# A change to a kernel

A Trainium2 kernel in raw Bass. Each change is traced through the code before it is run; then its result is given, and at the end why.

## The inputs

The reference program's inputs, by name, type and shape:

~~~text
L0_attn_x: float32 [4, 512, 512]
L0_attn_Wq: float32 [512, 512]
L0_attn_bq: float32 [512]
L0_attn_Wk: float32 [512, 512]
L0_attn_bk: float32 [512]
L0_attn_Wv: float32 [512, 512]
L0_attn_bv: float32 [512]
L0_attn_Wo: float32 [512, 512]
L0_attn_bo: float32 [512]
L0_ffn_SU_ug: float32 [512]
L0_ffn_SU_dp: float32 [2048]
L0_ffn_Wscale_ug: float32 [4096]
L0_ffn_Wscale_dp: float32 [512]
L0_ffn_W_up: float32 [2048, 512]
L0_ffn_W_gate: float32 [2048, 512]
L0_ffn_W_down: float32 [512, 2048]
L0_c: float32 [4, 512]
L0_wmod: float32 [512, 3072]
~~~

## The kernel

This version passes the check below. Parts that the changes do not touch are left out, as marked.

~~~python
from contextlib import ExitStack
import numpy as np
import concourse.bass as bass
from concourse import mybir
F32 = mybir.dt.float32
F32R = mybir.dt.float32r
ALU = mybir.AluOpType
ACT = mybir.ActivationFunctionType
AX = mybir.AxisListType
P = 128
B = 4
T = 512
H = 512
NT = T // P
KB = H // P
# ... lines 16 to 18 left out
G = NH // HG
# ... lines 20 to 23 left out
EB = IB // NE
# ... lines 25 to 35 left out
def rope_tables():
    inv = (np.float32(1.0) / np.float32(ROPE_BASE) ** (np.arange(0, HS, 2, dtype=np.float32) / np.float32(HS)))
    ang = np.arange(T, dtype=np.float32)[None, :] * inv.astype(np.float32)[:, None]
    cos, sin = np.cos(ang), np.sin(ang)
    c = np.repeat(cos, 2, axis=0)
    s = np.stack([-sin, sin], axis=1).reshape(HS, T)
# ... lines 42 to 47 left out
def build_program(nc, a, stop=4):
    ctx = ExitStack()
    def sem(name):
        return ctx.enter_context(nc.semaphore(name))
    def dram(name, shape):
        return nc.dram_tensor(name, shape, F32, kind="Internal").ap()
    with ctx:
        out_gate_d = dram("out_gate_d", (B, H))
        attn_d = dram("attn_d", (B, G, P, T))
# ... lines 57 to 59 left out
        def keep(name, shape, dt=F32):
            return ctx.enter_context(nc.sbuf_tensor(name, shape, dt))
        ident = keep("ident", [P, P])
        had = keep("had", [P, P], F32R)
# ... lines 64 to 66 left out
        neg_half = keep("neg_half", [P, NT])
        bank = [ctx.enter_context(nc.psum_tensor(f"bank{i}", [P, 512], F32)) for i in range(8)]
        pair_w = [keep(f"pair_w_{part}", [P, KB, H], F32R) for part in ("hi", "lo")]
        pair_x = [keep(f"pair_x_{part}", [P, KB, T], F32R) for part in ("hi", "lo")]
# ... lines 71 to 76 left out
        pair_o = [nc.alloc_sbuf_tensor_at(f"pair_o_{part}", [P, KB, T], F32R, offset=arena_at + i * KB * T * 4)
                  for i, part in enumerate(("hi", "lo"))]
        gab = keep("gab", [P, 4, H])
        stage_attention(nc, a, sem, bank, dict(
            ident=ident, had=had, cols=cols, modc=modc, ffn_scale=ffn_scale, neg_half=neg_half,
            mod_acc=mod_acc, attn_d=attn_d, wd_d=wd_d, out_gate_d=out_gate_d, tile_a=tile_a, tile_b=tile_b,
            pair_w=pair_w, pair_x=pair_x, arena=arena, pair_o=pair_o, gab=gab, ga_d=ga_d, x1_d=x1_d))
        if stop >= 3:
            h2_hi = keep("h2_hi", [P, KB, B * T], F32R)
            h2_lo = keep("h2_lo", [P, KB, B * T], F32R)
# ... lines 87 to 89 left out
            tensors = dict(
                ident=ident, had=had, cols=cols, modc=modc, neg_half=neg_half, attn_d=attn_d, mod_acc=mod_acc,
                out_gate_d=out_gate_d, x1_d=x1_d, wd_d=wd_d, ffn_scale=ffn_scale, h2_hi=h2_hi, h2_lo=h2_lo,
# ... lines 93 to 95 left out
            stage_tail(nc, a, sem, bank, tensors)
# ... lines 97 to 101 left out
def stage_attention(nc, a, sem, bank, t):
    ctx = ExitStack()
    with ctx:
        def sb(name, shape, dt=F32):
            return ctx.enter_context(nc.sbuf_tensor(name, shape, dt))
        w_hi, w_lo = ([t["pair_w"][part]] + [sb(f"w{n}_{name}", [P, KB, H], F32R) for n in "kv"]
                      for part, name in enumerate(("hi", "lo")))
        rope = [sb(f"rope_{n}", [P, T]) for n in ("cos", "sin")]
        xt = t["tile_a"]
        stats = sb("stats", [P, NT, 6])
        mean_var = sb("mean_var", [P, NT, 2])
        var_eps = sb("var_eps", [P, NT])
        rstd = sb("rstd", [P, NT])
        ht_f = sb("ht_f", [P, 2, T])
        ht = (t["pair_x"], t["pair_o"])
        qk_raw = sb("qk_raw", [P, 2, T])
        qk_swap = sb("qk_swap", [P, 2, T])
        qk_rot = sb("qk_rot", [P, 2, 2, T])
        bv_wide = sb("bv_wide", [P, H])
        v_sb = t["arena"][:, 2 * NT:4 * NT, :].rearrange("p (i t) n -> p i t n", i=2)
        probs = sb("probs", [P, HG, T])
        probs_t = [sb(f"probs_t{pair}", [P, HG, 2 * (pair + 1), 2 * P]) for pair in range(2)]
        neg_max = sb("neg_max", [P, 2, U])
        row_sum = sb("row_sum", [P, 2, U])
        row_inv = sb("row_inv", [P, U])
        inv_wide = sb("inv_wide", [P, NT, HG, HS])
        inv_t = sb("inv_t", [P, T])
        attn_out = sb("attn_out", [P, 2, T])
        rows = sb("rows", [P, P])
        had_raw = sb("had_raw", [P, P])
        silu_c = sb("silu_c", [P, KB, HS])
        mod_w = t["tile_b"]
        wdn = sb("wdn", [P, 2, INTER])
# ... lines 135 to 141 left out
        s_bank, turn_bank, pr, vo = bank[0:HG], bank[HG:HG + 2], bank[6], bank[7]
        names = ("w_loaded0 w_loaded1 w_loaded2 head_loaded0 head_loaded1 tables_loaded w_split_hi w_split_lo v_split head_hi head_lo x_loaded stats_done aggr_done "
# ... lines 144 to 151 left out
                 "wd_loaded wd_stored butterfly act_passed dve_passed pool_passed")
# ... lines 153 to 228 left out
        def _(sp):
# ... lines 230 to 235 left out
            for i, table in enumerate(("cos", "sin")):
                sp.dma_start(rope[i][:], a[table]).then_inc(s["tables_loaded"], 16)
# ... lines 238 to 240 left out
            sp.dma_start(had_raw[:], a["had"]).then_inc(s["had_loaded"], 16)
# ... lines 242 to 265 left out
            for m in range(M):
# ... lines 267 to 300 left out
                if m % 3 == 2 and m < 3 * KB:
                    k = m // 3
                    sp.wait_ge(s["butterfly"], (k + 1) * FLIES)
# ... lines 304 to 318 left out
        def _(pe):
            def project(kind, m, lo, hi):
                w, b = "qkvo".index(kind), m // G
                cs = slice(m % G * P, (m % G + 1) * P)
# ... lines 323 to 327 left out
                if lo == 0:
                    if (kind, m) == ("q", 1):
                        pe.wait_ge(s["qk_free"], qk_freed("q", 0))
                    elif kind == "q" and m and m + 1 < M:
                        pe.wait_ge(s["v_free"], m + 2)
                    elif kind == "q" and m:
                        pe.wait_ge(s["qk_free"], qk_freed("k", m - 1))
                    elif (kind, m) == ("k", M - 1):
                        pe.wait_ge(s["o_free"], 1)
                    elif kind == "o" and m < 2:
                        pe.wait_ge(s["qk_free"], qk_freed("qk"[m], M - 1))
                    elif kind == "o" and m < 6:
                        pe.wait_ge(s["o_free"], m)
                    elif kind == "o":
                        pe.wait_ge(s["exp_done"], M * U)
                    elif kind == "k" and m:
                        pe.wait_ge(s["qk_free"], qk_freed("q", m))
                    elif (kind, m) == ("v", 1):
                        pe.wait_ge(s["qk_free"], qk_freed("k", 1))
                    elif (kind, m) == ("v", 3):
                        pe.wait_ge(s["v_free"], 2)
                    elif (kind, m) == ("v", 2):
                        pe.wait_ge(s["v_free"], 1)
                    elif kind == "v" and m:
# ... lines 352 to 354 left out
                    elif kind in "qk" and m == 0:
                        pe.wait_ge(s["head_lo"], w + 1)
                    elif kind in "qk" and m == 1:
                        pe.wait_ge(s["w_split_lo"], w + 1)
                    elif (kind, m) == ("v", 0):
                        pe.wait_ge(s["v_split"], 1)
                for i in range(lo, hi):
# ... lines 362 to 368 left out
                    lhs, rhs = (h[:, kb, cs], wt[:, kb, :]) if kind in "vo" else (wt[:, kb, cs], h[:, kb, :])
# ... lines 370 to 492 left out
        def _(act):
# ... lines 494 to 507 left out
            nc.scalar.activation(silu_c[:, :, 0:B], s_bank[0][:, R_C:R_N].rearrange("p (b k) -> p k b", b=B),
                                 ACT.Silu).then_inc(s["silu_done"], 1)
            nc.scalar.activation(inv_t[:, 0:NT], t["neg_half"][:], ACT.Exp)
# ... lines 511 to 550 left out
            def evac_turn(m, q):
                if (m, q) in NORM_AT:
                    evac_norm(*NORM_AT[m, q])
                elif (m, q) in MOD_AT:
# ... lines 555 to 612 left out
        def _(dve):
# ... lines 614 to 626 left out
            def norm_aggregate(b):
# ... lines 628 to 631 left out
                nc.vector.tensor_scalar(var_eps[:], mean_var[:, :, 1], EPS, None, ALU.add).then_inc(s["vareps_done"], 1)
# ... lines 633 to 657 left out
            def add_v_bias(n):
# ... lines 659 to 661 left out
                nc.vector.tensor_tensor(v_sb[:, n // NT % 2, n % NT, :], (vo if n in (0, 2) else pr)[:], bv_wide[:],
                                        ALU.add).then_inc(s["v_free"], 1)
# ... lines 664 to 673 left out
            def normalize_output(m):
# ... lines 675 to 678 left out
                elif m >= 2:
                    dve.wait_ge(s[f"attn_stored{m % 2}"], m // 2 * 16)
                nc.vector.tensor_tensor(attn_out[:, m % 2, :], vo[:], inv_t[:], ALU.mult).then_inc(s["vo_free"], 1)
            def add_mod(b):
                dve.wait_ge(s["turn_free"], turned("mod", b) + 2)
                dve.wait_ge(s["mod_added"], b + 1)
                nc.vector.tensor_tensor(t["mod_acc"][:], ht_f[:, 1, :], t["mod_acc"][:], ALU.add).then_inc(s["mod_added"], 1)
            def gates(part):
# ... lines 687 to 694 left out
                else:
                    dve.wait_ge(s["gate_chain"], 3)
                    nc.vector.scalar_tensor_tensor(out=sign, in0=sign, scalar=-1.0, in1=size,
                                                   op0=ALU.add, op1=ALU.mult).then_inc(s["gate_chain"], 1)
# ... lines 699 to 727 left out
            def add_output(i):
# ... lines 729 to 731 left out
                nc.vector.tensor_tensor(x, x, ht_f[:, i % 2, :], ALU.add).then_inc(s["o_added"], 1)
            nc.vector.memset(t["neg_half"][:], -0.5).then_inc(s["c_zero"], 1)
# ... lines 734 to 749 left out
            nc.vector.tensor_scalar(t["modc"][:, 1, :, :], scale, 1.0, None, ALU.add).then_inc(s["modc_done"], 1)
# ... lines 751 to 760 left out
            for which in range(2):
# ... lines 762 to 765 left out
                nc.vector.tensor_tensor(qk_rot[:, 0, which, :], qk_rot[:, 0, which, :], qk_swap[:, which, :],
                                        ALU.add).then_inc(s["rotated"], 1)
            split_lo(1)
            def constants():
                dve.wait_ge(s["had_loaded"], 16)
                nc.vector.tensor_copy(t["had"][:], had_raw[:])
# ... lines 772 to 889 left out
        def _(pool):
# ... lines 891 to 894 left out
            def power(b):
                pool.wait_ge(s["vareps_done"], b + 1)
                nc.gpsimd.tensor_tensor(rstd[:], var_eps[:], t["neg_half"][:], ALU.pow).then_inc(s["rstd_done"], 1)
# ... lines 898 to 903 left out
            def rope_add(m, which):
                pool.wait_ge(s["sin_done"], 2 * m + which + 1)
                pool.wait_ge(s["cos_done"], 2 * m + which + 1)
                nc.gpsimd.tensor_tensor(qk_rot[:, m % 2, which, :], qk_rot[:, m % 2, which, :], qk_swap[:, which, :],
                                        ALU.add).then_inc(s["rotated"], 1)
# ... lines 909 to 918 left out
            def add_bias(i):
# ... lines 920 to 923 left out
                nc.gpsimd.tensor_tensor(x, x, gab[:, 2 * (i // NT) + 1, :], ALU.add).then_inc(s["x_ready"], 1)
# ... lines 925 to 931 left out
            def fly(b, i):
# ... lines 933 to 935 left out
                else:
                    pool.wait_ge(s["butterfly"], b * FLIES + level * FLY_PIECES)
# ... lines 938 to 942 left out
                nc.gpsimd.tensor_tensor(w[:, ms, op, ns], v[:, ms, 0, ns], v[:, ms, 1, ns],
                                        (ALU.add, ALU.subtract)[op]).then_inc(s["butterfly"], 1)
# ... lines 945 to 975 left out
                    for kb in POOL_WO.get((m, q), ()):
                        split_wo_lo(kb)
                    for of, kb in POOL_OT.get((m, q), ()):
                        split_ot_lo(of, kb)
                    for i in POOL_X.get((m, q), ()):
                        add_bias(i)
            for h in range(HG):
                mask(M * U - HG + h)
            split_ot_lo(3, 2)
            for kb in range(KB):
                split_ot_lo(2, kb)
def weight_step(nc, t, wd_t, j, out):
    if j < 2 * EB:
        which, ib = divmod(j, EB)
        for kb in range(KB):
            ins = nc.tensor.transpose(out[:, kb * P:(kb + 1) * P], t["raw_ug"][:, which, ib, kb * P:(kb + 1) * P],
                                      t["ident"][:])
    elif j % 2 == 0:
        ib = j // 2 - EB
        for ht in range(KB):
            ins = nc.tensor.transpose(out[:, ht * P:(ht + 1) * P], t["raw_dn"][:, ht, ib * P:(ib + 1) * P], t["ident"][:])
    else:
        for i, part in enumerate(wd_t):
            ins = nc.tensor.matmul(out[:], t["had"][:], part, start=i == 0, stop=i == 1)
    return ins
def weight_parts(wd_t, slot, j):
    if j < 2 * EB:
        which, ib = divmod(j, EB)
        return [w[:, which, :, ib * P:(ib + 1) * P] for w in slot[0:2]]
    if j % 2 == 0:
        return wd_t
    return [w[:, j // 2 - EB, :] for w in slot[2:4]]
def weight_source(j, out):
    return out[:].rearrange("p (k n) -> p k n", k=KB) if j < 2 * EB else out[:]
def slice_rows(a, t):
    return (a["L0_ffn_W_up"].rearrange("(e i p) h -> e p i h", i=EB, p=P),
            a["L0_ffn_W_gate"].rearrange("(e i p) h -> e p i h", i=EB, p=P),
            t["wd_d"].rearrange("k p (e n) -> e p k n", n=EB * P))
def stage_tail(nc, a, sem, bank, t):
    ctx = ExitStack()
    with ctx:
        def sb(name, shape, dt=F32):
            return ctx.enter_context(nc.sbuf_tensor(name, shape, dt))
        wo_hi, wo_lo = t["pair_x"]
        ot_parts = {2: t["pair_o"], 3: t["pair_w"]}
        wd_t = [t["wd_t_hi"][:], nc.alloc_sbuf_tensor_at("wd_t_lo", [P, H], F32R, offset=t["mod_acc_at"])[:]]
        gab = t["gab"]
        act_f = sb("act_f", [P, 2, T])
        gated = act_f
        z_at = nc.sbuf_base
# ... lines 1026 to 1031 stand in the diff
        rstd = sb("rstd2", [P, B, NT])
        shift = sb("shift2", [P, B, NT])
        z = (z_even, t["arena"][:, 0:NT, :]) * 2
        z2 = (t["tile_b"][:], t["arena"][:, NT:2 * NT, :], t["tile_a"][:], t["arena"][:, NT:2 * NT, :])
        ACC_AT = (2, 3, 1, 0)
        def acc(b, tt):
            return t["arena"][:, ACC_AT[b] * NT + tt, :]
        def acc_of(b):
            return t["arena"][:, ACC_AT[b] * NT:(ACC_AT[b] + 1) * NT, :]
        slots = [t["slot0"], [w[:].rearrange("p a n -> p (a n)").rearrange("p (w k n) -> p w k n", w=2, k=KB)
                              for w in t["pair_w"]] + wdn1]
        act_hi, act_lo = (x[:].rearrange("p (a i) t -> p a i t", a=2) for x in t["pair_x"])
        out_gate, last_y = (gab[:, 2 * i:2 * i + 2, :] for i in range(2))
# ... lines 1045 to 1053 stand in the diff
            if n < 0:
                return bank[4 + i % 2], i - 2
            return bank[4 + n % 3], i - 3 if n > 2 else (i - 2, i - 2, -1)[n]
        names = ("x3_loaded gab_loaded x_ready o_psum o_free o_added "
                 "stats_done aggr_done vareps_done rstd_done shift_done normed tr_psum tr_free "
                 "x1_stored1 x1_stored2 x1_stored3 fly1 fly2 h_psum hi_done h_free "
                 "modc_psum modc_chain ug0_loaded dn0_loaded prep0_psum prep0_hi prep0_lo "
                 "ug_loaded dn_loaded turned prep_psum prep_hi prep_lo g_psum u_psum silu_done "
                 "act_done act_hi_done act_split y_psum acc_done og_loaded0 og_loaded1 x1_loaded0 x1_loaded1 "
                 "acc_gated acc_based out_done out_stored act_passed")
        s = {n: sem("c_" + n) for n in names.split()}
        block = ctx.enter_context(nc.Block())
        SB, CB = (slice(n * HS, n * HS + B) for n in (1, 2))
        BE = B * EB
        LAST = NE - 1
        fs = t["ffn_scale"]
        x_by_batch = a["L0_attn_x"].rearrange("b (t p) h -> b p t h", p=P)
        x1_by_batch = t["x1_d"].rearrange("b t p h -> b p t h")
        out_by_batch = a["out"].rearrange("b (t p) h -> b p t h", p=P)
        up_blocks, gate_blocks = (a[n].rearrange("(e j i) (k a c) -> e a i k j c", e=NE, i=SQ, k=KB, a=QD)
                                  for n in ("L0_ffn_W_up", "L0_ffn_W_gate"))
        down_blocks = t["wd_d"].rearrange("k (f i) (e g a c) -> e a g i k f c", i=SQ, e=NE, g=EB, a=QD)
        raw_ug = t["raw_ug"][:].rearrange("p w i n -> p w (i n)").rearrange("p w (k j c) -> p w k j c", k=KB, c=SQ)
        raw_dn = t["raw_dn"][:].rearrange("p k n -> p (k n)").rearrange("p (g k f c) -> p g k f c", g=EB, k=KB, c=SQ)
        JB = P // SQ
        def o_tile(i):
            return (i // NT - 2) * NT + i % NT
        def turn_source(j):
            if j < 2 * EB:
                which, ib = divmod(j, EB)
                return raw_ug[:, which, :, ib * JB:(ib + 1) * JB, :]
            return raw_dn[:, j // 2 - EB, :, :, :]
        def turn_number(e, j):
            return (e - 1) * 3 * EB + (j if j < 2 * EB else EB + j // 2)
        def is_turned(j):
            return j < 2 * EB or j % 2 == 0
        def step_source(e, j):
            if not is_turned(j):
                return prep_bank[:]
            out = turned[:, turn_number(e, j) % 2, :]
            return out.rearrange("p (k n) -> p k n", k=KB) if j < 2 * EB else out
        def steps_at(e, j):
            if e == LAST:
                return ()
            return ((), (), (0,), (1,), (2,), (3, 4), (5, 6), (7,))[j] if e == 0 else (j,)
        def order():
            for e in range(NE):
                for j in range(BE):
                    downs = []
                    if e == 0:
                        downs = {4: [0], 5: [1], 6: [2]}.get(j, [])
                    elif j % EB == 0:
# ... lines 1106 to 1131 left out
                if i == 14:
                    sp.wait_ge(s["prep0_psum"], 2 * EB)
                    load(1)
                sp.wait_ge(s["o_added"], o_tile(i) + 1)
                sp.dma_start(t["x1_d"][b, tt], x_home(t, b)[:, tt, :]).then_inc(s[f"x1_stored{b}"], 16)
            for b in range(2):
                sp.dma_start(out_gate[:, b, :], t["out_gate_d"][b].partition_broadcast(P)).then_inc(s[f"og_loaded{b}"], 16)
            for b in (2, 3):
                sp.wait_ge(s[f"x1_stored{b}"], 16 * NT)
            sp.wait_ge(s["prep0_psum"], WEIGHT_STEPS - 1)
            load_down(1)
            sp.wait_ge(s["h_psum"], 3 * KB)
            sp.dma_start(x1[0][:], x1_by_batch[0]).then_inc(s["x1_loaded0"], 16)
            for e in range(2, NE):
                sp.wait_ge(s["turned"], turn_number(e - 1, 2 * EB - 1) + 1)
                load(e)
                sp.wait_ge(s["turned"], turn_number(e, 0))
                load_down(e)
            sp.wait_ge(s["prep_lo"], LAST * WEIGHT_STEPS)
            sp.dma_start(x1[1][:], x1_by_batch[1]).then_inc(s["x1_loaded1"], 16)
            for b in range(1, B):
                sp.wait_ge(s["acc_based"], b * NT)
                if b + 1 < B:
                    sp.dma_start(x1[(b + 1) % 2][:], x1_by_batch[b + 1]).then_inc(s[f"x1_loaded{(b + 1) % 2}"], 16)
                sp.wait_ge(s["out_done"], b * NT)
                sp.dma_start(out_by_batch[b - 1], acc_of(b - 1)).then_inc(s["out_stored"], 16)
                if b + 1 < B:
                    sp.dma_start(out_gate[:, (b + 1) % 2, :], t["out_gate_d"][b + 1].partition_broadcast(P)).then_inc(
                        s[f"og_loaded{(b + 1) % 2}"], 16)
            for tt in range(NT):
                sp.wait_ge(s["out_done"], (B - 1) * NT + tt + 1)
                sp.dma_start(out_by_batch[B - 1][:, tt, :], acc(B - 1, tt)).then_inc(s["out_stored"], 16)
            sp.wait_ge(s["out_stored"], 16 * (B - 1 + NT))
        @block.tensor
        def _(pe):
            def output(i):
                b, tt = divmod(i, NT)
                hi, lo = ot_parts[b]
                ts = slice(tt * P, (tt + 1) * P)
                n = o_tile(i)
                if n >= 2:
                    pe.wait_ge(s["o_free"], n - 1)
                for kb in range(KB):
                    for part, (ot_, wo_) in enumerate(((hi, wo_hi), (lo, wo_hi), (hi, wo_lo))):
                        ins = nc.tensor.matmul(o_bank[n % 2][:], ot_[:, kb, ts], wo_[:, kb, :],
                                               start=kb == 0 and part == 0, stop=kb == KB - 1 and part == 2)
                ins.then_inc(s["o_psum"], 1)
            def transposes(b):
                for kb in range(KB):
# ... lines 1181 to 1187 stand in the diff
                            pe.wait_ge(s["normed"], b * NT + tt + 1)
                        ins = nc.tensor.transpose(t_bank[n % 2][:, tt * P:(tt + 1) * P],
# ... lines 1190 to 1210 stand in the diff
                        pe.wait_ge(s["prep0_lo"], j if j % 2 else j - 1)
                    if j >= 2 * EB:
                        pe.wait_ge(s["silu_done"], j - 2 * EB + 1)
                    weight_step(nc, t, wd_t, j, prep0_bank[j]).then_inc(s["prep0_psum"], 1)
            def up_gate(e, j):
                b, ib = divmod(j, EB)
                i = e * BE + j
                hi, lo = slots[e % 2][0:2]
                if e == 0 and ib == 0:
                    pe.wait_ge(s["h_free"], (b + 1) * KB)
                if e == 0 and j < EB:
                    pe.wait_ge(s["o_free"], 2 * NT - 1 + j)
                if (e, j) == (0, 0):
                    pe.wait_ge(s["prep0_lo"], 2 * EB)
                if e == 0 and EB <= j < 3 * EB:
                    pe.wait_ge(s["prep0_lo"], EB + j + 1)
                pe.wait_ge(s["act_done"], i + 1)
                for which, bk, done in ((1, g_bank, "g_psum"), (0, u_bank, "u_psum")):
                    for kb in range(KB):
                        for n, (w, h) in enumerate(((hi, t["h2_hi"]), (hi, t["h2_lo"]), (lo, t["h2_hi"]))):
                            ins = nc.tensor.matmul(bk[ib % 2][:], w[:, which, kb, ib * P:(ib + 1) * P],
                                                   h[:, kb, b * T:(b + 1) * T], start=kb == 0 and n == 0,
                                                   stop=kb == KB - 1 and n == 2)
                    ins.then_inc(s[done], 1)
            def down(n_):
                e, b = divmod(n_, B)
                half = b % 2
                hi, lo = slots[e % 2][2:4]
                pe.wait_ge(s["act_split"], n_ * EB + EB + 2)
                if e:
                    pe.wait_ge(s["prep_lo"], e * WEIGHT_STEPS)
                elif b == 0:
                    pe.wait_ge(s["h_free"], B * KB)
                for tt in range(NT):
                    ts = slice(tt * P, (tt + 1) * P)
                    out, last = y_place(n_ * NT + tt)
                    if last >= 0:
                        pe.wait_ge(s["acc_done"], last + 1)
                    for ib in range(EB):
                        for n, (x, w) in enumerate(((act_hi, hi), (act_lo, hi), (act_hi, lo))):
                            ins = nc.tensor.matmul(out[:], x[:, half, ib, ts], w[:, ib, :],
                                                   start=ib == 0 and n == 0, stop=ib == EB - 1 and n == 2)
                    ins.then_inc(s["y_psum"], 1)
            def prep(e, j):
                if is_turned(j):
                    return
                pe.wait_ge(s["prep_lo"], (e - 1) * WEIGHT_STEPS + j)
                weight_step(nc, t, wd_t, j, prep_bank).then_inc(s["prep_psum"], 1)
            for out, rs in zip(modc_bank, (SB, CB)):
                for kb in range(KB):
                    ins = nc.tensor.transpose(out[:, kb * B:(kb + 1) * B], t["mod_acc"][rs, kb * P:(kb + 1) * P],
                                              t["ident"][rs, rs])
                ins.then_inc(s["modc_psum"], 1)
            for i in range(8, 11):
# ... lines 1265 to 1273 stand in the diff
            output(15)
            for e, j, downs in order():
                if e and j == 0:
                    pe.wait_ge(s["prep_lo"], (e - 1) * WEIGHT_STEPS + 2 * EB)
                up_gate(e, j)
                if e == 0 and j < 2 * EB:
                    weights((2 * EB + j,))
                if (e, j) == (0, 0):
                    hadamard_128(1)
# ... lines 1283 to 1292 stand in the diff
                for n_ in downs:
                    down(n_)
            down(NE * B - 1)
        @block.scalar
        def _(act):
            def weights(steps):
                for j in steps:
                    act.wait_ge(s["prep0_psum"], j + 1)
                    nc.scalar.activation(weight_parts(wd_t, t["slot0"], j)[0], weight_source(j, prep0_bank[j]),
                                         ACT.Copy).then_inc(s["prep0_hi"], 1)
            def normalize(b):
                act.wait_ge(s["shift_done"], b + 1)
                if b:
                    act.wait_ge(s[f"x1_stored{b}"], 16 if b == 1 else 16 * NT)
                for tt in range(NT):
                    x = x_home(t, b)[:, tt, :]
                    nc.scalar.activation(x, x, ACT.Identity, bias=shift[:, b, tt:tt + 1],
                                         scale=rstd[:, b, tt:tt + 1]).then_inc(s["normed"], 1)
            def evacuate(b):
                if b == 0:
                    act.wait_ge(s["modc_chain"], 4)
                if b >= 2:
                    act.wait_ge(s["h_psum"], (b - 1) * KB)
                for kb in range(KB):
                    n = b * KB + kb
                    act.wait_ge(s["tr_psum"], n + 1)
                    nc.scalar.activation(z[b][:, kb, :], t_bank[n % 2][:], ACT.Identity,
                                         bias=t["modc"][:, 2, kb, b:b + 1],
                                         scale=t["modc"][:, 3, kb, b:b + 1]).then_inc(s["tr_free"], 1)
# ... lines 1322 to 1335 stand in the diff
                if (e, j) == (0, 0):
                    act.wait_ge(s["o_added"], 2 * NT)
                wait_apart(act, s["act_passed"], (s["g_psum"], i + 1), (s["act_split"], i + 1))
                nc.scalar.activation(act_f[:, ib % 2, :], g_bank[ib % 2][:], ACT.Silu,
                                     scale=fs[:, 1, e * EB + ib:e * EB + ib + 1]).then_inc(s["silu_done"], 1)
                if (e, j) == (0, 0):
                    normalize(2)
                if e == 0 and j < 2 * EB:
                    weights((2 * EB + j,))
                if (e, j) == (0, 0):
                    transform_hi(1)
                if (e, j) == (0, 1):
# ... lines 1348 to 1357 stand in the diff
                        act.wait_ge(s["turned"], turn_number(e + 1, step) + 1)
                    else:
                        act.wait_ge(s["prep_psum"], e * EB + step // 2 - EB + 1)
                    nc.scalar.activation(weight_parts(wd_t, slots[(e + 1) % 2], step)[0], step_source(e + 1, step),
                                         ACT.Copy).then_inc(s["prep_hi"], 1)
        @block.vector
        def _(dve):
            def gate_output(i):
                n = o_tile(i)
                dve.wait_ge(s["o_psum"], n + 1)
                if i == 12:
                    dve.wait_ge(s["gab_loaded"], 16)
                if n >= 2:
                    dve.wait_ge(s["o_added"], n - 1)
                nc.vector.tensor_tensor(gated[:, n % 2, :], o_bank[n % 2][:], gab[:, 2 * (i // NT - 2), :],
                                        ALU.mult).then_inc(s["o_free"], 1)
            def add_output(i):
                n = o_tile(i)
                dve.wait_ge(s["o_free"], n + 1)
                dve.wait_ge(s["x_ready"], n + 1)
                x = x_home(t, i // NT)[:, i % NT, :]
                nc.vector.tensor_tensor(x, x, gated[:, n % 2, :], ALU.add).then_inc(s["o_added"], 1)
            def row_stats(b, tt):
                if b >= 2:
                    dve.wait_ge(s["o_added"], o_tile(b * NT + tt) + 1)
                nc.vector.bn_stats(stats[:, tt, :], x_home(t, b)[:, tt, :]).then_inc(s["stats_done"], 1)
            def aggregate(b):
                dve.wait_ge(s["stats_done"], (b + 1) * NT)
                for tt in range(NT):
                    nc.vector.bn_aggr(mean_var[:, b, tt, :], stats[:, tt, :]).then_inc(s["aggr_done"], 1)
                dve.wait_ge(s["aggr_done"], (b + 1) * NT)
                nc.vector.tensor_scalar(var_eps[:, b, :], mean_var[:, b, :, 1], EPS, None, ALU.add).then_inc(s["vareps_done"], 1)
            def shift_of(b):
                dve.wait_ge(s["rstd_done"], b + 1)
                nc.vector.scalar_tensor_tensor(out=shift[:, b, :], in0=mean_var[:, b, :, 0], scalar=-1.0, in1=rstd[:, b, :],
                                               op0=ALU.mult, op1=ALU.mult).then_inc(s["shift_done"], 1)
            def modulation():
                dve.wait_ge(s["modc_psum"], 2)
                modc = t["modc"]
                to_shift, to_scale = (bk[:, 0:KB * B].rearrange("p (k b) -> p k b", k=KB) for bk in modc_bank)
                nc.vector.tensor_copy(modc[:, 2, :, :], to_shift).then_inc(s["modc_chain"], 1)
                nc.vector.tensor_scalar(modc[:, 3, :, :], to_scale, 1.0, None, ALU.add).then_inc(s["modc_chain"], 1)
                dve.wait_ge(s["modc_chain"], 2)
# ... lines 1401 to 1414 stand in the diff
                    dve.wait_ge(s["prep0_hi"], j + 1)
                    hi, lo = weight_parts(wd_t, t["slot0"], j)
                    nc.vector.tensor_tensor(lo, weight_source(j, prep0_bank[j]), hi.bitcast(F32),
                                            ALU.subtract).then_inc(s["prep0_lo"], 1)
            def transform_lo(b):
# ... lines 1420 to 1426 stand in the diff
            def activations(e, j):
                b, ib = divmod(j, EB)
                i = e * BE + j
                n_ = e * B + b
                half = b % 2
                dve.wait_ge(s["silu_done"], i + 1)
                dve.wait_ge(s["u_psum"], i + 1)
                f = act_f[:, ib % 2, :]
                nc.vector.scalar_tensor_tensor(out=f, in0=u_bank[ib % 2][:], scalar=fs[:, 0, e * EB + ib:e * EB + ib + 1],
                                               in1=f, op0=ALU.mult, op1=ALU.mult).then_inc(s["act_done"], 1)
                dve.wait_ge(s["act_done"], i + 3)
                if ib == 0 and n_ >= 2:
                    dve.wait_ge(s["y_psum"], (n_ - 1) * NT)
                nc.vector.tensor_copy(act_hi[:, half, ib, :], f).then_inc(s["act_hi_done"], 1)
                dve.wait_ge(s["act_hi_done"], i + 1)
                nc.vector.tensor_tensor(act_lo[:, half, ib, :], f, act_hi[:, half, ib, :].bitcast(F32),
                                        ALU.subtract).then_inc(s["act_split"], 1)
            def accumulate(n_):
                b = n_ % B
                for tt in range(NT):
                    i = n_ * NT + tt
                    dve.wait_ge(s["y_psum"], i + 1)
                    y = y_place(i)[0]
                    if n_ < B:
                        nc.vector.tensor_copy(acc(b, tt), y[:]).then_inc(s["acc_done"], 1)
                    else:
                        dve.wait_ge(s["acc_done"], i - B * NT + 1)
                        nc.vector.tensor_tensor(acc(b, tt), y[:], acc(b, tt), ALU.add).then_inc(s["acc_done"], 1)
            def base(b, tt):
                at = b * NT + tt
                if tt == 0:
                    dve.wait_ge(s[f"og_loaded{b % 2}"], 16 * (b // 2 + 1))
                    dve.wait_ge(s[f"x1_loaded{b % 2}"], 16 * (b // 2 + 1))
                    dve.wait_ge(s["acc_done"], (LAST - 1) * B * NT + (b + 1) * NT)
                nc.vector.tensor_tensor(acc(b, tt), acc(b, tt), out_gate[:, b % 2, :], ALU.mult).then_inc(s["acc_gated"], 1)
                dve.wait_ge(s["acc_gated"], at + 1)
                nc.vector.tensor_tensor(acc(b, tt), acc(b, tt), x1[b % 2][:, tt, :], ALU.add).then_inc(s["acc_based"], 1)
            def finish(b):
                for tt in range(NT):
                    n = b * NT + tt
                    i = (LAST * B + b) * NT + tt
                    dve.wait_ge(s["y_psum"], i + 1)
                    if n >= 2:
                        dve.wait_ge(s["out_done"], n - 1)
                    nc.vector.tensor_tensor(last_y[:, tt % 2, :], y_place(i)[0][:], out_gate[:, b % 2, :],
                                            ALU.mult).then_inc(s["acc_done"], 1)
                    dve.wait_ge(s["acc_done"], i + 1)
                    dve.wait_ge(s["acc_based"], n + 1)
                    nc.vector.tensor_tensor(acc(b, tt), last_y[:, tt % 2, :], acc(b, tt), ALU.add).then_inc(s["out_done"], 1)
            def close(n_):
                if n_ < LAST * B:
                    accumulate(n_)
                else:
                    finish(n_ - LAST * B)
            def turn(e, j):
                if j == 0:
                    dve.wait_ge(s["ug_loaded"], 16 * 2 * QD * e)
                if j == 2 * EB:
                    dve.wait_ge(s["dn_loaded"], 16 * QD * EB * e)
                n = turn_number(e, j)
                if n >= 2:
                    dve.wait_ge(s["prep_lo"], prep_number(n - 2) + 1)
                nc.vector.transpose(turned[:, n % 2, :], turn_source(j)).then_inc(s["turned"], 1)
            def prep_number(n):
                e, i = divmod(n, 3 * EB)
                return e * WEIGHT_STEPS + (i if i < 2 * EB else 2 * (i - EB))
            def evict_output(i):
                gate_output(i)
                add_output(i)
            def row_statistics(b):
                for tt in range(NT):
                    row_stats(b, tt)
                aggregate(b)
            modulation()
            row_statistics(0)
            evict_output(8)
            shift_of(0)
            evict_output(9)
# ... lines 1505 to 1520 stand in the diff
            for e, j, downs in order():
                for step in steps_at(e, j):
# ... lines 1523 to 1529 stand in the diff
                    weights((2 * EB + j,))
                if (e, j) == (0, 0):
                    transform_lo(1)
# ... lines 1533 to 1545 stand in the diff
                for step in steps_at(e, j):
                    dve.wait_ge(s["prep_hi"], e * WEIGHT_STEPS + step + 1)
                    hi, lo = weight_parts(wd_t, slots[(e + 1) % 2], step)
                    nc.vector.tensor_tensor(lo, step_source(e + 1, step), hi.bitcast(F32),
                                            ALU.subtract).then_inc(s["prep_lo"], 1)
                if (e, j) >= (LAST - 1, BE - 1) and (e, j) != (LAST, BE - 1):
                    b, ib = divmod((j + 1) % BE, EB)
                    for tt in range(ib * NT // EB, (ib + 1) * NT // EB):
                        base(b, tt)
            close(NE * B - 1)
        @block.gpsimd
        def _(pool):
            def add_bias(i):
                if i == 12:
                    pool.wait_ge(s["x3_loaded"], 16)
                    pool.wait_ge(s["gab_loaded"], 16)
                x = x_home(t, i // NT)[:, i % NT, :]
                nc.gpsimd.tensor_tensor(x, x, gab[:, 2 * (i // NT - 2) + 1, :], ALU.add).then_inc(s["x_ready"], 1)
# ... lines 1564 to 1594 stand in the diff
    "cos": rope_tables()[0],
    "sin": rope_tables()[1],
}
def kernel(**inputs):
    import concourse.bacc as _bacc
    from concourse.bass_utils import run_bass_kernel_spmd as _run
    nc = _bacc.Bacc("TRN2", target_bir_lowering=False, num_devices=1)
    arrays, aps = {}, {}
    for name, value in [*inputs.items(), *_CONSTANTS.items()]:
        value = np.ascontiguousarray(value)
        arrays[f"in_{name}"] = value
        aps[name] = nc.dram_tensor(f"in_{name}", value.shape, mybir.dt.from_np(value.dtype), kind="ExternalInput").ap()
    aps["out"] = nc.dram_tensor("out_0", (B, T, H), F32, kind="ExternalOutput").ap()
    build_program(nc, aps)
    return _run(nc, [arrays], core_ids=[0]).results[0]["out_0"]
~~~

## The check

Each version is built for the chip and then run in the instruction-level simulator with its race detector on. The run must end, and the outputs must be finite and agree with the reference within bounds. A version can fail by a data race, a semaphore race, a deadlock, NaN or inf, wrong values, a read of memory that it has not written, or a refusal by the build. The simulator fills memory that was never written with NaN and refuses most reads of bytes that still belong to an earlier tile. The race detector takes semaphore waits and drains, with what follows from them, as order. Queue order serves between TensorE's matmuls and transposes, except in the row-tile case below; on another engine it does not order a compute instruction's write after an earlier compute instruction's read, whatever the distance. It also counts as data races, when nothing orders them, two engines on one PSUM bank and 32-partition quadrant, reads included; two matmuls from different row tiles of one tiling mode into one bank and quadrant; and two Pool instructions in which different Q7 cores both read or both write the same 16 partitions, the cores being counted from each operand's start partition. A wait on an engine's compute instruction covers its earlier compute instructions. Most reads of SBUF or PSUM bytes last written under another tensor's name are refused, padding included.

## Change 1, to the kernel above

~~~diff
--- before.py
+++ after.py
@@ -1026,6 +1026,7 @@
         z_even = sb("z", [P, KB, T])[:]
         wdn1 = [nc.alloc_sbuf_tensor_at(f"wdn1_{part}", [P, EB, H], F32R, offset=z_at + i * EB * H * 4)
                 for i, part in enumerate(("hi", "lo"))]
+        table = sb("table", [P, NT])
         stats = sb("stats2", [P, NT, 6])
         mean_var = sb("mean_var2", [P, B, NT, 2])
         var_eps = sb("var_eps2", [P, B, NT])
@@ -1045,9 +1046,9 @@
         turned = t["tile_b"][:, 0:2, :]
         x1 = (t["tile_a"], t["tile_b"])
         o_bank, t_bank = bank[0:2], bank[6:8]
-        h_bank = (bank[2:6],) + (bank[4:8],) * (B - 1)
+        h_bank = bank[4:8]
         modc_bank = bank[2:4]
-        prep0_bank = bank[2:6] + bank[0:2] * 2
+        prep0_bank = bank[2:4] * 2 + bank[0:2] * 2
         g_bank, u_bank, prep_bank = bank[0:2], bank[2:4], bank[7]
         def y_place(i):
             n = i - B * NT
@@ -1181,7 +1182,7 @@
                     n = b * KB + kb
                     if n >= 2:
                         pe.wait_ge(s["tr_free"], n - 1)
-                    if b >= 2 and kb < 2:
+                    if b and kb < 2:
                         pe.wait_ge(s["h_free"], (b - 1) * KB + 2 + kb + 1)
                     for tt in range(NT):
                         if kb == 0:
@@ -1190,21 +1191,21 @@
                                                   x_home(t, b)[:, tt, kb * P:(kb + 1) * P], t["ident"][:])
                     ins.then_inc(s["tr_psum"], 1)
             def hadamard_128(b):
-                pe.wait_ge(s["fly2"], 2 * b + 2)
-                if b == 0:
-                    pe.wait_ge(s["prep0_lo"], 2 * EB)
                 for kb in range(KB):
-                    if b == 1 and kb < 2:
-                        pe.wait_ge(s["h_free"], 2 + kb + 1)
-                    elif b > 1:
+                    pe.wait_ge(s["fly2"], 2 * b + kb // 2 + 1)
+                    if b:
                         pe.wait_ge(s["h_free"], (b - 1) * KB + kb + 1)
-                    nc.tensor.matmul(h_bank[b][kb][:], t["had"][:].bitcast(F32), z[b][:, kb, :], start=True,
+                    if b == 2 and kb >= 2:
+                        pe.wait_ge(s["tr_free"], 3 * KB + kb + 1)
+                    nc.tensor.matmul(h_bank[kb][:], t["had"][:].bitcast(F32), z[b][:, kb, :], start=True,
                                      stop=True).then_inc(s["h_psum"], 1)
             def weights(steps):
                 for j in steps:
                     if j == 0:
                         pe.wait_ge(s["modc_chain"], 2)
                         pe.wait_ge(s["ug0_loaded"], 32)
+                    if EB <= j < 2 * EB:
+                        pe.wait_ge(s["prep0_lo"], j - EB + 1)
                     if j == 2 * EB:
                         pe.wait_ge(s["dn0_loaded"], 16)
                     if j > 2 * EB:
@@ -1265,9 +1266,10 @@
                 output(i)
             transposes(0)
             output(11)
-            weights(range(2 * EB))
+            weights(range(EB))
             output(12)
             hadamard_128(0)
+            weights(range(EB, 2 * EB))
             output(13)
             transposes(1)
             output(14)
@@ -1283,10 +1285,9 @@
                 if (e, j) == (0, 1):
                     transposes(2)
                 if (e, j) == (0, 2):
+                    transposes(3)
                     hadamard_128(2)
                 if (e, j) == (0, 3):
-                    transposes(3)
-                if (e, j) == (0, 4):
                     hadamard_128(3)
                 for step in steps_at(e, j):
                     prep(e + 1, step)
@@ -1322,14 +1323,16 @@
             def transform_hi(b):
                 for kb in range(KB):
                     act.wait_ge(s["h_psum"], b * KB + kb + 1)
-                    nc.scalar.activation(t["h2_hi"][:, kb, b * T:(b + 1) * T], h_bank[b][kb][:],
+                    nc.scalar.activation(t["h2_hi"][:, kb, b * T:(b + 1) * T], h_bank[kb][:],
                                          ACT.Copy).then_inc(s["hi_done"], 1)
             normalize(0)
             evacuate(0)
-            weights(range(2 * EB))
+            weights(range(EB))
             normalize(1)
             transform_hi(0)
+            weights(range(EB, 2 * EB))
             evacuate(1)
+            nc.scalar.activation(table[:], t["neg_half"][:], ACT.Silu)
             for e, j, _ in order():
                 i = e * BE + j
                 ib = j % EB
@@ -1348,10 +1351,9 @@
                     evacuate(2)
                     normalize(3)
                 if (e, j) == (0, 2):
+                    evacuate(3)
                     transform_hi(2)
                 if (e, j) == (0, 3):
-                    evacuate(3)
-                if (e, j) == (0, 4):
                     transform_hi(3)
                 for step in steps_at(e, j):
                     if is_turned(step):
@@ -1401,14 +1403,15 @@
                 sign = t["cols"][:, R_SUU:R_SUU + KB].unsqueeze(2).to_broadcast([P, KB, B])
                 for n in (2, 3):
                     nc.vector.tensor_tensor(modc[:, n, :, :], modc[:, n, :, :], sign, ALU.mult).then_inc(s["modc_chain"], 1)
-            def differences_1(b):
+            def butterfly(b):
                 dve.wait_ge(s["tr_free"], (b + 1) * KB)
                 v = z[b].rearrange("p (m a) n -> p m a n", a=2)
                 w = z2[b].rearrange("p (m a) n -> p m a n", a=2)
+                nc.vector.tensor_tensor(w[:, :, 0, :], v[:, :, 0, :], v[:, :, 1, :], ALU.add).then_inc(s["fly1"], 1)
                 nc.vector.tensor_tensor(w[:, :, 1, :], v[:, :, 0, :], v[:, :, 1, :], ALU.subtract).then_inc(s["fly1"], 1)
-            def differences_2(b):
                 dve.wait_ge(s["fly1"], 2 * b + 2)
                 zb, wb = z[b], z2[b]
+                nc.vector.tensor_tensor(zb[:, 0:2, :], wb[:, 0:2, :], wb[:, 2:4, :], ALU.add).then_inc(s["fly2"], 1)
                 nc.vector.tensor_tensor(zb[:, 2:4, :], wb[:, 0:2, :], wb[:, 2:4, :], ALU.subtract).then_inc(s["fly2"], 1)
             def weights(steps):
                 for j in steps:
@@ -1420,7 +1423,7 @@
                 for kb in range(KB):
                     dve.wait_ge(s["hi_done"], b * KB + kb + 1)
                     cs = slice(b * T, (b + 1) * T)
-                    nc.vector.tensor_tensor(t["h2_lo"][:, kb, cs], h_bank[b][kb][:], t["h2_hi"][:, kb, cs].bitcast(F32),
+                    nc.vector.tensor_tensor(t["h2_lo"][:, kb, cs], h_bank[kb][:], t["h2_hi"][:, kb, cs].bitcast(F32),
                                             ALU.subtract).then_inc(s["h_free"], 1)
             dve.sem_inc(s["act_done"], 2)
             dve.sem_inc(s["act_split"], 2)
@@ -1505,16 +1508,15 @@
             row_statistics(1)
             evict_output(10)
             shift_of(1)
-            differences_1(0)
+            butterfly(0)
             evict_output(11)
-            differences_2(0)
-            weights(range(2 * EB))
+            weights(range(EB))
             evict_output(12)
             transform_lo(0)
+            weights(range(EB, 2 * EB))
             evict_output(13)
-            differences_1(1)
             evict_output(14)
-            differences_2(1)
+            butterfly(1)
             evict_output(15)
             row_statistics(2)
             shift_of(2)
@@ -1523,7 +1525,6 @@
                     if is_turned(step):
                         turn(e + 1, step)
                 if (e, j) == (0, 4):
-                    transform_lo(3)
                     close(0)
                 activations(e, j)
                 if e == 0 and j < 2 * EB:
@@ -1533,13 +1534,12 @@
                     row_statistics(3)
                 if (e, j) == (0, 1):
                     shift_of(3)
-                    differences_1(2)
-                    differences_2(2)
+                    butterfly(2)
                 if (e, j) == (0, 2):
                     transform_lo(2)
+                    butterfly(3)
                 if (e, j) == (0, 3):
-                    differences_1(3)
-                    differences_2(3)
+                    transform_lo(3)
                 for n_ in downs:
                     if n_:
                         close(n_)
@@ -1564,31 +1564,15 @@
             def power(b):
                 pool.wait_ge(s["vareps_done"], b + 1)
                 nc.gpsimd.tensor_tensor(rstd[:, b, :], var_eps[:, b, :], t["neg_half"][:], ALU.pow).then_inc(s["rstd_done"], 1)
-            def sums_1(b):
-                pool.wait_ge(s["tr_free"], (b + 1) * KB)
-                v = z[b].rearrange("p (m a) n -> p m a n", a=2)
-                w = z2[b].rearrange("p (m a) n -> p m a n", a=2)
-                nc.gpsimd.tensor_tensor(w[:, :, 0, :], v[:, :, 0, :], v[:, :, 1, :], ALU.add).then_inc(s["fly1"], 1)
-            def sums_2(b):
-                pool.wait_ge(s["fly1"], 2 * b + 2)
-                zb, wb = z[b], z2[b]
-                nc.gpsimd.tensor_tensor(zb[:, 0:2, :], wb[:, 0:2, :], wb[:, 2:4, :], ALU.add).then_inc(s["fly2"], 1)
             for i in range(8, 11):
                 add_bias(i)
             power(0)
             add_bias(11)
             power(1)
-            sums_1(0)
-            sums_2(0)
             for i in range(12, 16):
                 add_bias(i)
-            sums_1(1)
-            sums_2(1)
             power(2)
             power(3)
-            for b in (2, 3):
-                sums_1(b)
-                sums_2(b)
 _CONSTANTS = {
     "ident": np.eye(P, dtype=np.float32),
     "had": hadamard(P),
~~~

### Trace

1. Hunks, in order.
- `table`: a new SBUF tile [P, NT] (16 bytes per partition), placed after `z` and the aliased `wdn1`.
- `h_bank` becomes banks 4 to 7 for every batch. `prep0_bank` becomes banks 2,3,2,3,0,1,0,1.
- `transposes`: the `h_free` wait now applies for `b` nonzero instead of `b >= 2`.
- `hadamard_128`: `fly2` is waited per half, `h_free` for every b > 0, and `tr_free` for b == 2, kb >= 2. The `prep0_lo` wait is gone.
- PE `weights`: a new `prep0_lo` wait for the second EB steps.
- PE, ACT and DVE call order: weights split into two halves; `transposes(3)` moves to (0,2) before `hadamard_128(2)`; `hadamard_128(3)` moves to (0,3).
- ACT: a Silu into `table`; `evacuate(3)` and `transform_hi(2)` at (0,2); `transform_hi(3)` at (0,3).
- DVE: `butterfly` replaces the four half-functions, with new placements; `transform_lo(3)` moves to (0,3).
- Pool: `sums_1` and `sums_2` are removed.

2. Constants. `steps_at` hands out steps 0 to 7, and a slot has 2*EB up/gate steps and 2*EB down steps, so EB = 2 and BE = 8. KB = NT = 4. `prep0_bank` has 4 + 4 = 8 entries, enough for j = 0..7.

3. `table`: `wdn1` occupies 2 * EB * H * 4 = 8192 bytes from `z_at`, and `z` is KB * T * 4 = 8192 bytes, so `table` starts beyond the alias. Its only writer is the ACT Silu, its source `neg_half` is filled in the earlier stage, and no printed line reads it. SBUF to SBUF on ScalarE is legal.

4. Banks 2 and 3. Modulation transposes write them first; do steps 0 and 1 wait for the DVE reads? `pe.wait_ge(s["modc_chain"], 2)` at j == 0 covers both. Steps 2 and 3 reuse the banks: the new wait is `prep0_lo` 1 and 2, and each `prep0_lo` increment is the DVE subtraction that itself waited for `prep0_hi`. Both readers are finished. `up_gate(0,0)` writes bank 2 after `prep0_lo` >= 4, which also covers bank 3 for j = 1.

5. Removed `prep0_lo` wait in `hadamard_128(0)`. It protected banks shared with prep0. The Hadamard now writes banks 4 to 7. Banks 6 and 7 were last used by `transposes(0)`. `fly2` >= 1 comes from a DVE instruction that follows `dve.wait_ge(s["tr_free"], (b + 1) * KB)` = 4, so ACT has read all four transposes. The removal is covered.

6. `butterfly`: for b = 0, two `fly1` increments, a wait for `fly1` >= 2, then two `fly2`. That wait also orders the writes of `zb` behind the reads of `v`. kb 0 and 1 need `fly2` >= 1 (the sum in `zb[:, 0:2]`), kb 2 and 3 need >= 2 (the difference). For b = 1 the values are 3 and 4. All increments are now on one engine, so the counts name definite instructions. The Pool blocks removed took only waits on `tr_free` and `fly1` with them, and DVE retains both.

7. First trips of `transposes`.
- b = 0: n = 0..3, banks 6,7,6,7, `tr_free` 1 and 2 for n = 2, 3.
- b = 1: kb = 0 waits `h_free` >= 0 + 2 + 0 + 1 = 3, kb = 1 waits 4. These are the DVE reads of banks 6 and 7 from `hadamard_128(0)`, earlier on PE. Satisfiable: ACT runs `transform_hi(0)` before `evacuate(1)`, and DVE runs `transform_lo(0)` after `evict_output(12)`.
- DVE's `evict_output(14)` needs an output queued after `transposes(1)`, but `h_free` 4 precedes it on DVE, so no cycle there. ACT's `weights(range(EB, 2 * EB))` before `evacuate(1)` matches PE order as well.

8. `hadamard_128(1)` at (0,0): kb = 0..3 wait `h_free` 1..4, and `fly2` 3 comes after `tr_free` 8, so banks 6 and 7 are free of `transposes(1)`. DVE's `transform_lo(1)` at (0,0) then lifts `h_free` to 8.

9. Middle trip, `transposes(2)` at (0,1): the waits are `h_free` 4 + 2 + 0 + 1 = 7 and 8. `hadamard_128(1)` is already issued, so both arrive. `evacuate(2)` waits for `h_psum` 4, which frees `z[0]`. `up_gate(0,2)` waits for `h_free` (1 + 1) * 4 = 8, reached.

10. Last trip, `transposes(3)` at (0,2). The PE code is now `transposes(3)` then `hadamard_128(2)`. With b = 3, kb = 0 the line `pe.wait_ge(s["h_free"], (b - 1) * KB + 2 + kb + 1)` gives 2 * 4 + 2 + 0 + 1 = 11. Which increment is the eleventh? `transform_lo` adds four per batch, so 9 to 12 are batch 2. The eleventh is `transform_lo(2)` at kb = 2.

11. Can `transform_lo(2)` run? It waits for `hi_done` 2 * 4 + 1 = 9 first. `transform_hi(2)` on ACT waits for `h_psum` 9, and stands behind `evacuate(3)`, whose `tr_psum` target is n + 1 = 13. `h_psum` 9 comes from `hadamard_128(2)`, which stands behind `transposes(3)` in the PE stream. `tr_psum` 13 comes from `transposes(3)` itself, kb = 0, behind the very wait in question. So PE waits for `h_free` 11, DVE for `hi_done` 9, ACT for `tr_psum` 13, and each depends on PE.

12. Might something else raise `h_free`? The printed lines give `.then_inc(s["h_free"], 1)` only in `transform_lo`. The two `dve.sem_inc` calls name `act_done` and `act_split`. Lines 1106 to 1131 (the end of `order` and the start of the SP code) are left out; no printed consumer expects additional `h_free` counts, since `up_gate` and `down` use exact multiples of KB. In the old order `hadamard_128(2)` came at (0,2) and `transposes(3)` at (0,3), so 11 was reachable. The new `tr_free` wait for b == 2 (15 and 16) shows the intended ordering, with `transposes(3)` between the butterfly and the Hadamard, but the b = 3 case of the `h_free` wait still demands the old one.

13. Remaining places. `hadamard_128(2)` kb = 2, 3 would wait for `tr_free` 15 and 16, matching `evacuate(3)` on banks 6 and 7. `butterfly(3)` shares `z2` with batch 1; DVE's wait for `hi_done` 8 in `transform_lo(1)` follows from the Hadamard that waited for `fly2` 4, so those reads are complete. `evacuate(3)` waits for `h_psum` 8, so `z[1]`, the same arena rows, has been read. None of these yields an earlier fault. The definition of `x_home` is left out, and nothing is concluded from it.

14. Weighing. The bank and butterfly changes close up to (0,2), with no race found before that point. The cycle at `transposes(3)` does not depend on timing: `h_free` can reach only 8 while PE requires 11. The forecast is a deadlock at e = 0, j = 2.

Verdict before the run: it deadlocks (chance of passing: 3 in 100).

### Result

The version deadlocked.

~~~text
DeadlockException: Deadlock detected!
simulate(): machine quiescent with 24 timeline(s) still parked — deadlock:
  core 0 I-10004: parked on SemWait { wait: SyncWait { sync_type: semaphore, id: 203, ant_name: Some("c_tr_psum"), wait_mode: sem_ge_imm, wait_value: Some(13), wait_reg: None }, receive_overhead_ns: 8 }
  core 0 I-10574: parked on SemWait { wait: SyncWait { sync_type: semaphore, id: 211, ant_name: Some("c_hi_done"), wait_mode: sem_ge_imm, wait_value: Some(9), wait_reg: None }, receive_overhead_ns: 7 }
[cut]
~~~

## Trying a fix

Steps 10 and 11 found it: `c_tr_psum` 13 is ACT's `evacuate(3)`, `c_hi_done` 9 is DVE's `transform_lo(2)`; PE's line is cut. For b = 3 the `h_free` wait must go: `transposes(2)` already took 7 and 8, and `tr_free` 11 and 12 cover its banks.

~~~diff
--- before.py
+++ after.py
@@ -1183,5 +1183,5 @@
                     if n >= 2:
                         pe.wait_ge(s["tr_free"], n - 1)
-                    if b and kb < 2:
+                    if b in (1, 2) and kb < 2:
                         pe.wait_ge(s["h_free"], (b - 1) * KB + 2 + kb + 1)
                     for tt in range(NT):
~~~

Without 11 and 12, `transposes(3)` needs only `normed` and `tr_free`, which ACT raises before its wait for `h_psum` 9. `hadamard_128(2)` then follows, held off banks 6 and 7 by `tr_free` 15 and 16. `transform_lo(2)`, `butterfly(3)` and `hadamard_128(3)` come in turn, and `down(0)` still waits for `h_free` 16. The risk is a race after (0,2) that the deadlock hid, above all through `x_home`, which is left out. Chance of passing: 88 in 100.

The patched version passed the check.

The pass confirms that the ring is gone and that `x_home` hides no fault from the simulator; nothing was run on a chip. The patch cures the fault and gives up no part of the change. "the `h_free` wait must go" is too strong: a reachable target, such as 8, would end the ring too, though it is redundant. The printed code shows no second place to mend.

## Why change 1 failed

The deciding rule comes from the code: a wait must not need an increment that its own queue's later instructions enable. In the starting kernel the `h_free` target for b = 3 was reachable and needed, since `hadamard_128(2)` came first and wrote banks 6 and 7. A chip would hang too (not run); the Trainium skill's "Debugging Trainium Hangs" lists unsatisfiable semaphore waits as a cause.

The trace in hindsight. Steps 10 and 11 decided it and hold. Step 12 rested partly on left-out lines for its claim that nothing else raises `h_free`; the result agrees with it. Step 13 left `x_home` open, and the patched version shows no fault there in the simulator. The `table` tile, the removed `prep0_lo` wait and the merged butterfly, closed in steps 3, 5 and 6, all stand in the patched version, though no run tested them alone.

To carry over. When a change reorders blocks in an engine's queue, recompute each cumulative semaphore target in them, and check that the increments it needs do not depend on work now queued behind the wait. Here the bank reuse that the wait had guarded had moved too, to `hadamard_128(2)`.
